# A change to a kernel

A Trainium2 kernel in raw Bass. Each change is traced through the code before it is run; then its result is given, and at the end why.

## The inputs

From the reference program:

~~~python
kernel_name = 'mk_gnn_preln_d4_gnn_r32_72e0b2'
~~~

The reference program's inputs, by name, type and shape:

~~~text
x: float32 [3125, 128]
src: int32 [53125]
dst: int32 [53125]
edge_attr_64: float32 [53125, 64]
edge_type_20: int32 [53125]
edge_weight: float32 [53125]
L0_gnn_W1: float32 [192, 128]
L0_gnn_b1: float32 [128]
L0_gnn_W2: float32 [128, 128]
L0_gnn_b2: float32 [128]
L0_gnn_U1: float32 [256, 128]
L0_gnn_c1: float32 [128]
L0_gnn_U2: float32 [128, 128]
L0_gnn_c2: float32 [128]
L1_gnn_W: float32 [128, 128]
L1_gnn_b: float32 [128]
L1_gnn_bn_gamma: float32 [128]
L1_gnn_bn_beta: float32 [128]
L1_gnn_ln_gamma: float32 [128]
L1_gnn_ln_beta: float32 [128]
L2_gnn_relation_embed: float32 [20, 128]
L3_gnn_qkv_w: float32 [384, 128]
L3_gnn_qkv_b: float32 [384]
L3_gnn_out_w: float32 [128, 128]
L3_gnn_out_b: float32 [128]
~~~

## The kernel

This version passes the check below. Parts that the changes do not touch are left out, as marked.

~~~python
from contextlib import ExitStack, contextmanager
import concourse.bass as bass
# ... lines 3 to 8 stand in the diff
AX = mybir.AxisListType
P = 128
BIG = 1.0e30
PART = 2
PARTS = 10
MSGS = 5
GROUP = 5
PITCH = 136
ROW = 68
def program(nc, x_in, src, dst, attr, etype, eweight, W1, b1, W2, b2, U1, c1, U2, c2, gW, gb, bn_g, bn_b,
            ln_g, ln_b, rel, qkv_w, qkv_b, out_w, out_b, out):
    N, D = x_in.shape
    E, A = attr.shape
    NREL = rel.shape[0]
    WN = 125
    NW = N // WN
    EJ = E // WN
    HEADS = 8
    HD = D // HEADS
    PER_TURN = PART * PARTS
    T = -(-((E + NW * (P - 1)) // P) // PER_TURN) * PER_TURN
    TURNS = T // PER_TURN
    NQ = T // PART
    assert N == NW * WN and E == EJ * WN and D == 128 and A == 64 and NW % 5 == 0
# ... lines 33 to 48 left out
            def sb(name, shape, dt=F32):
                return ctx.enter_context(nc.sbuf_tensor(f"{title}_{name}", shape, dt))
# ... lines 51 to 53 left out
    def pipeline(eng, steps):
        furthest = max(ahead for ahead, _ in steps)
        peeled = -(-furthest // PARTS)
        def straight(parts):
            for at in parts:
                for ahead, f in steps:
                    if 0 <= at + ahead < NQ:
                        f((at + ahead) // PARTS, (at + ahead) % PARTS)
        straight(range(-furthest, 0))
        with eng.Fori(0, TURNS - peeled) as g:
            for p in range(PARTS):
                for ahead, f in steps:
                    f(g + (p + ahead) // PARTS, (p + ahead) % PARTS)
        straight(range((TURNS - peeled) * PARTS, NQ))
# ... lines 68 to 85 left out
    with outer:
        PS = outer.enter_context(nc.psum_tensor("PS", [P, 8 * 512], F32))
        def bank(b, parts, cols, at=0):
            return PS[0:parts, b * 512 + at:b * 512 + at + cols]
# ... lines 90 to 104 left out
        iota1 = keep("iota1", [P, P])
# ... lines 106 to 128 left out
        with stage("places") as (sb, sem):
# ... lines 130 to 134 left out
            keys = sb("keys", [WN, 3, EJ], I32)
            wts = sb("wts", [WN, EJ])
# ... lines 137 to 142 left out
            onehot = sb("onehot", [WN, NW, EJ], BF16)
            cum_all = sb("cum", [P, NW * EJ])
            cum = cum_all[0:WN, :]
            cumw = cum[:, :].rearrange("p (w j) -> p w j", j=EJ)
            kf = H[:, :, :].rearrange("p w d -> p (w d)")[:, 0:5 * EJ].rearrange("p (i j) -> p i j", i=5)
            ki = sb("ki", [WN, EJ], I32)
            place = sb("place", [WN, 2, EJ], I32)
            small = sb("small", [WN, 10, NW])
            smalli = sb("smalli", [WN, 2, NW], I32)
            wcmp = sb("wcmp", [TQ, 4, NW])
# ... lines 153 to 165 stand in the diff
            iota_b = sb("iota_b", [WN, P], BF16)
# ... lines 167 to 176 stand in the diff
            counted, summed = sem("counted"), sem("summed")
            wins, wins_out, wins_in = sem("wins"), sem("wins_out"), sem("wins_in")
            dve_link, placed = sem("dve_link"), sem("placed")
            attr_in = [sem(f"attr_in{h}") for h in range(2)]
# ... lines 181 to 183 left out
            with nc.Block() as block:
                @block.sync
                def _(sp):
                    sp.wait_ge(zero_ready, 1)
                    for i, a in enumerate((dst, src, etype)):
# ... lines 189 to 191 left out
                    z = zeros[:, :].unsqueeze(1).broadcast_to([P, T // ZT, ZT * ROW])
                    sp.dma_start(dst_rows.rearrange("(l g t) c -> l g (t c)", l=P, t=ZT), z).then_inc(zeroed, 16)
                    plain = [(X[:, :, :], by_window(x_in)), (W1a[:, :], W1[0:D, :]), (W1b[:, :], W1[D:D + A, :]),
                             (raw[:, 4, :], W2), (U1a[:, :], U1[0:D, :]), (U1b[:, :], U1[D:2 * D, :]), (U2s[:, :], U2),
                             (gWs[:, :], gW), (raw[:, 3, :], out_w),
                             (b2col[:, :], b2.unsqueeze(1)), (qkvb[:, :], qkv_b.partition_broadcast(WN)),
                             (c1col[:, :], c1.unsqueeze(1)),
                             (raw[:, 0:3, :], qkv_w.rearrange("(i p) d -> p i d", p=P))]
                    plain += [(relraw[32 * i:32 * i + NREL, :], rel) for i in range(3)]
                    plain += [(vecs[:, i, :], a.partition_broadcast(WN)) for i, a in enumerate((gb, bn_g, bn_b, ln_g, ln_b, out_b, b1, c2))]
# ... lines 202 to 207 left out
                    for i, o in enumerate((off_d, off_s)):
# ... lines 209 to 211 left out
                    def load(c):
                        for h, (lo, n) in enumerate(HALF):
                            if not isinstance(c, int):
                                sp.wait_ge(scattered[h], c * (16 * n))
                            sp.dma_start(rowbuf[:, lo:lo + n, 0:A], at[:, bass.ds(c * RING + lo, n), :]).then_inc(attr_in[h], 16)
# ... lines 217 to 223 left out
                def _(pool):
# ... lines 225 to 244 left out
                    def send(c):
                        for h, (lo, n) in enumerate(HALF):
                            pool.wait_ge(staged, c * 2 + (h + 1))
                            pool.sem_inc(staged_seen, 1)
                            pool.wait_ge(attr_in[h], c * 16 + 16)
                            pool.sem_inc(staged_seen, 1)
# ... lines 251 to 258 left out
                def _(act):
                    act.wait_ge(turned, 1)
                    act.copy(qkvT[:, :], bank(0, P, 3 * D)).then_inc(turned_out, 1)
                    act.copy(outT[:, :], bank(1, P, D)).then_inc(turned_out, 1)
                    act.copy(W2T[:, :], bank(1, P, D, D)).then_inc(turned_out, 1)
                    act.wait_ge(turned, 2)
                    act.copy(W2U[:, :], bank(1, P, D, 2 * D))
                    act.copy(b2U[:, :], bank(1, 1, D, 3 * D))
                    act.wait_ge(placed, 1)
                    def put(c):
                        for h, (lo, n) in enumerate(HALF):
                            if not isinstance(c, int):
                                act.wait_ge(scattered[h], c * (16 * n))
                            j = bass.ds(c * RING + lo, n)
                            act.copy(rowbuf[:, lo:lo + n, A:ROW], meta[:, j, 0:4])
                            act.copy(placebuf[:, lo:lo + n], place[:, 0, j]).then_inc(staged, 1)
# ... lines 275 to 278 left out
                def _(pe):
                    pe.wait_ge(consts, 2)
                    for k in range(2):
                        if k == 1:
                            pe.wait_ge(weights_in, 16 * 24)
                            for i in range(3):
                                nc.tensor.transpose(bank(0, P, D, i * D), raw[:, i, :], ident[:, :])
                            for i in (3, 4):
                                last = nc.tensor.transpose(bank(1, P, D, (i - 3) * D), raw[:, i, :], ident[:, :])
                            last.then_inc(turned, 1)
                            pe.wait_ge(turned_out, 3)
                            nc.tensor.matmul(bank(1, P, D, 2 * D), W2T[:, :], U1b[:, :], start=True, stop=True)
                            nc.tensor.matmul(bank(1, 1, D, 3 * D), b2col[:, :], U1b[:, :], start=True, stop=True).then_inc(turned, 1)
                        pe.wait_ge(counted, k + 1)
                        nc.tensor.matmul(bank(2 + k, WN, NW), lower[0:WN, 0:WN], small[:, 1, :], start=True, stop=True)
# ... lines 294 to 310 stand in the diff
                def _(dve):
                    link = Chain(dve, dve_link)
                    v = nc.vector
                    v.memset(relraw[:, :], 0.0)
                    v.memset(zeros[:, :], 0.0).then_inc(zero_ready, 1)
# ... lines 316 to 323 left out
                    kv, hi, lo, fix, acc_place = (kf[:, i, :] for i in range(5))
                    for k in range(2):
                        link(v.tensor_copy(kv, keys[:, k, :]))
                        link(v.tensor_scalar(ki[:, :], kv, 1.0 / WN, None, ALU.mult))
                        link(v.tensor_copy(hi, ki[:, :]))
                        link(v.scalar_tensor_tensor(out=lo, in0=hi, scalar=-float(WN), in1=kv, op0=ALU.mult, op1=ALU.add))
                        for op, bound, sign in ((ALU.is_lt, 0.0, -1.0), (ALU.is_ge, float(WN), 1.0)):
                            link(v.tensor_scalar(fix, lo, bound, sign, op, ALU.mult))
                            link(v.tensor_tensor(hi, hi, fix, ALU.add))
                            link(v.scalar_tensor_tensor(out=lo, in0=fix, scalar=-float(WN), in1=lo, op0=ALU.mult, op1=ALU.add))
                        if k == 0:
                            link(v.tensor_scalar(meta[:, :, 1], lo, 1.0, None, ALU.add))
                        else:
                            link(v.tensor_scalar(fix, lo, 1.0, 32.0, ALU.add, ALU.mult))
                            link(v.tensor_copy(lo, keys[:, 2, :]))
                            link(v.tensor_tensor(fix, fix, lo, ALU.add))
# ... lines 340 to 348 stand in the diff
                        link(last)
                        flat = onehot[:, :, :].rearrange("p w j -> p (w j)")
                        link(v.tensor_tensor_scan(cum[:, :], flat, flat, 0.0, ALU.add, ALU.max))
                        ends, count, tiles, tcum, off = (small[:, i, :] for i in range(5))
                        link(v.tensor_copy(ends, cumw[:, :, EJ - 1]))
                        link(v.tensor_copy(count[:, 0:1], ends[:, 0:1]))
                        v.tensor_tensor(count[:, 1:NW], ends[:, 1:NW], ends[:, 0:NW - 1], ALU.subtract).then_inc(counted, 1)
                        dve.wait_ge(summed, k + 1)
                        total = bank(4 + k, WN, NW)
                        link(v.tensor_scalar(smalli[:, 0, :], total, float(P - 1), None, ALU.add))
                        link(v.tensor_scalar(smalli[:, 1, :], smalli[:, 0, :], 7, None, ALU.arith_shift_right))
# ... lines 360 to 363 left out
                        link(v.tensor_tensor(off, tcum, tiles, ALU.subtract))
                        link(v.tensor_scalar(off, off, float(P), -1.0, ALU.mult, ALU.add))
                        link(v.tensor_tensor(off, off, bank(2 + k, WN, NW), ALU.add))
                        link(v.tensor_tensor(off, off, ends, ALU.subtract))
                        link(v.tensor_tensor(off, off, count, ALU.add))
                        for w in range(NW):
                            last = v.scalar_tensor_tensor(out=cumw[:, w, :], in0=cumw[:, w, :], scalar=off[:, w:w + 1],
                                                          in1=onehot[:, w, :], op0=ALU.add, op1=ALU.mult)
                        link(last)
                        link(v.tensor_reduce(acc_place, cumw.rearrange("p w j -> p j w"), AX.X, ALU.add))
                        link(v.tensor_copy(ki[:, :], acc_place))
                        link(v.tensor_scalar(place[:, k, :], ki[:, :], 7, None, ALU.arith_shift_right))
                        link(v.tensor_copy(fix, place[:, k, :]))
                        link(v.scalar_tensor_tensor(out=lo, in0=fix, scalar=-float(P), in1=acc_place, op0=ALU.mult, op1=ALU.add))
                        if k == 0:
                            link(v.scalar_tensor_tensor(out=place[:, 0, :], in0=lo, scalar=float(T), in1=fix, op0=ALU.mult,
                                                        op1=ALU.add))
                            dve.sem_inc(placed, 1)
                        else:
                            link(v.tensor_copy(codes[:, :, 1], lo))
                            link(v.tensor_scalar(codes[:, :, 0], fix, float(T // 2), None, ALU.subtract))
                            dve.sem_inc(placed, 1)
                        link(v.tensor_tensor(wcmp[:, :, :], tcum[0:TQ, :].unsqueeze(1).broadcast_to([TQ, 4, NW]),
                                             tcol[:, :].unsqueeze(2).broadcast_to([TQ, 4, NW]), ALU.is_le))
# ... lines 388 to 390 left out
                    dve.sem_inc(spots_used, LAG)
                    with dve.Fori(0, CHUNKS) as c:
                        for h, (lo_, n) in enumerate(HALF):
                            v.tensor_copy(smallbuf[:, lo_:lo_ + n, :], codes[:, bass.ds(c * RING + lo_, n), :]).then_inc(codes_in, 1)
                            dve.wait_ge(codes_in, c * 2 + (h + 1))
                            for s in range(lo_, lo_ + n):
# ... lines 397 to 403 stand in the diff
                    dve.wait_ge(consts, 2)
                    v.tensor_copy(ones_b[:, :], ones[:, :])
                    v.tensor_copy(ident_b[:, :], ident[:, :])
                    v.tensor_scalar(ident128[:, :], ident[:, :], float(P), None, ALU.mult)
                    v.tensor_scalar(lane_diag[:, :], ident[:, :], lane[:, 0:1], None, ALU.mult)
                    dve.wait_ge(weights_in, 16 * 24)
                    hi_, rest = relpart[:, 0, :], relpart[:, 1, :]
# ... lines 411 to 421 stand in the diff
                        link(v.tensor_copy(smeta[:, 0:T, i], parti))
        QM = keep("QM", [WN, NW * PITCH])
        qmw = QM[:, :].rearrange("p (w c) -> p w c", c=PITCH)
        QM3 = keep("QM3", [WN, 3, NW * PITCH], BF16)
        qm3w = [QM3[:, i, :].rearrange("p (w c) -> p w c", c=PITCH) for i in range(3)]
        scores = keep("scores", [P, T, HEADS])
        def over_windows(col):
            return col.unsqueeze(2).broadcast_to([WN, NW, D])
        def over_nodes(row):
            return row.unsqueeze(1).broadcast_to([WN, NW, D])
        mean, var, std, rstd = (stat[:, i, :] for i in range(4, 8))
        def normalise(dve, link, squared, rooted, n, src_, eps=1e-5):
# ... lines 434 to 436 left out
            link(v.tensor_tensor(aux[:, :, :], src_, over_windows(mean), ALU.subtract))
# ... lines 438 to 450 left out
        def product(title, source, weight, width, prepare, prepare_root, finish, store, at_end=None):
            with stage(title) as (sb, sem):
# ... lines 453 to 459 left out
                with nc.Block() as block:
                    @block.vector
                    def _(dve):
                        link = Chain(dve, link_sem)
                        prepare(dve, link, squared, rooted)
                        dve.sem_inc(ready, 1)
                        dve.sem_inc(finished, 1)
# ... lines 467 to 483 left out
                    def _(pe):
                        pe.sem_inc(turned, 1)
                        pe.sem_inc(mixed, 1)
# ... lines 487 to 506 left out
        def edge_pass(kind, table, meta, off, name):
            with stage(name) as (sb, sem):
                MW = 2 if meta is tmeta else 4
                gbuf = sb("gbuf", [P, PARTS, PART, 2 * D if kind == "score" else D])
                slot = sb("slot", [P, PARTS, PART], I32)
                mslot = sb("mslot", [P, PARTS, PART, MW])
                if kind != "score":
                    S = sb("S", [P, PARTS, PART, WN])
                    hm = sb("hm", [P, MSGS, PART, PITCH])
                lt = sb("lt", [P, 2, PART, P], BF16 if kind in ("rel", "score", "attend") else F32)
                tmp = sb("tmp", [P, MSGS, PART, D])
                idx_ready, idx_seen, released = sem("idx_ready"), sem("idx_seen"), sem("released")
                landed = [sem(f"landed{p}") for p in range(PARTS)]
                s_ready, turned, turned_out, mixed, used = (sem("s_ready"), sem("turned"), sem("turned_out"),
                                                            sem("mixed"), sem("used"))
                msg_ready, added, made = sem("msg_ready"), sem("added"), sem("made")
                meta_ready = sem("meta_ready")
                index_made, cleared, pe_seen = sem("index_made"), sem("cleared"), sem("pe_seen")
# ... lines 525 to 527 left out
                dl = (lambda p: mslot[:, p, :, 2]) if kind == "rel" else (lambda p: mslot[:, p, :, 1])
# ... lines 529 to 534 left out
                if kind == "rel":
                    toh = sb("toh", [P, PARTS, PART, 3 * 32], BF16)
                if kind in ("score", "attend"):
                    Sb = sb("Sb", [P, PARTS, PART, WN], BF16)
                    product_done = sem("product_done")
                    dsc = sb("dsc", [P, MSGS, PART, HEADS])
                    dmax = sb("dmax", [P, MSGS, PART, HEADS])
                    nodes_ready, shifted = sem("nodes_ready"), sem("shifted")
                    stored = [sem(f"stored{p}") for p in range(PARTS)]
                if kind == "score":
                    G = GROUP * PART
                    R = G * HEADS
                    GROUPS = NQ // GROUP
                    assert PARTS == 2 * GROUP and R <= P and HEADS * T <= 2 * NW * PITCH
                    dsel = sb("dsel", [P, 2, 2, G, HEADS])
# ... lines 550 to 553 left out
                    mrhs = sb("mrhs", [P, 2, G, HEADS + 1])
# ... lines 555 to 559 left out
                    cand = acc[:, :, :].rearrange("p k c -> p (k c)")[:, 0:HEADS * T].rearrange("p (h t) -> p h t", h=HEADS)
                    off_ready, off_spread, link2 = sem("off_ready"), sem("off_spread"), sem("link2")
                    picked, lanes_turned, dl_out, scanned, back = (sem("picked"), sem("lanes_turned"), sem("dl_out"),
                                                                   sem("scanned"), sem("back"))
                    back_out, runs_ready, spread, kept, gap_ready = (sem("back_out"), sem("runs_ready"), sem("spread"),
                                                                     sem("kept"), sem("gap_ready"))
# ... lines 566 to 572 stand in the diff
                landing = 16 * (1 if kind == "attend" else PART)
                def summed_at(p, cols):
                    return PS[0:WN, (p % 2) * 512:(p % 2) * 512 + PART * 256].rearrange("n (k c) -> n k c", k=PART)[:, :, 0:cols]
                def turned_at(p, parts, cols=P):
                    return PS[0:parts, (2 + p % 2) * 512:(2 + p % 2) * 512 + PART * 256].rearrange("n (k c) -> n k c", k=PART)[:, :, 0:cols]
# ... lines 578 to 581 left out
                with nc.Block() as block:
                    @block.gpsimd
                    def _(pool):
                        def gather(g, p):
                            pool.wait_ge(idx_ready, part(g, p) + 1)
                            pool.sem_inc(idx_seen, 1)
                            for k in range(PART):
                                pool.indirect_dma_start(
                                    out=gbuf[:, p, k, :], out_offset=None, in_=table,
                                    in_offset=bass.IndirectOffsetOnAxis(ap=slot[:, p, k:k + 1], axis=0)
                                ).then_inc(landed[p], 16)
                        if table is not None:
                            pipeline(pool, [(0, gather)])
                    @block.sync
                    def _(sp):
                        if kind == "mlp":
                            def fetch(g, p):
                                sp.wait_ge(turned, part(g, p) + 1)
                                sp.wait_ge(meta_ready, part(g, p) + 1)
                                sp.dma_start(rows[:, p, :, :], by_src[:, tile(g, p), :]).then_inc(rows_in[p], 16)
                            pipeline(sp, [(0, fetch)])
                        if kind == "score":
                            def store_v(g, p):
                                sp.wait_ge(landed[p], (g + 1) * landing)
                                sp.dma_start(by_lane(edge_v)[:, tile(g, p), :], gbuf[:, p, :, D:2 * D]).then_inc(stored[p], 16)
                            for p in range(PARTS):
                                sp.sem_inc(stored[p], 16)
# ... lines 609 to 611 left out
                        if kind == "attend":
                            def fetch_v(g, p):
                                sp.wait_ge(msg_ready, part(g, p) + 1)
                                sp.dma_start(gbuf[:, p, :, :], by_lane(edge_v)[:, tile(g, p), :]).then_inc(landed[p], 16)
                            pipeline(sp, [(0, fetch_v)])
                    @block.scalar
                    def _(act):
                        if kind != "gcn":
                            act.sem_inc(turned_out, 2)
                        act.sem_inc(made, MSGS)
                        if AHEAD:
                            act.sem_inc(meta_ready, PARTS)
                        if kind not in ("mlp", "attend"):
                            act.wait_ge(index_made, 1)
                        def pick(g, p):
                            act.wait_ge(rows_free, part(g, p) + 1)
                            if kind == "score":
                                act.wait_ge(stored[p], g * 16 + 16)
                            if kind == "mlp":
# ... lines 631 to 634 left out
                        def pick_meta(g, p):
                            act.wait_ge(released, part(g, p) + 1)
                            if kind == "gcn":
                                act.copy(lanes[:, p, :], meta[:, tile(g, p), 1])
                            m = rows[:, p, :, A:ROW] if kind == "mlp" else meta[:, tile(g, p), :]
                            act.copy(mslot[:, p, :, :], m).then_inc(meta_ready, 1)
                        def evacuate(g, p):
                            q = part(g, p)
                            parts = {"mlp": A, "rel": 96}.get(kind, WN)
                            act.wait_ge(turned, q + (1 + AHEAD))
                            act.wait_ge(mixed, q + 1)
                            act.copy(lt[0:parts, p % 2, :, :], turned_at(p, parts) if kind == "mlp" else turned_b(p, parts)).then_inc(turned_out, 1)
                        def relu(g, p):
                            q = part(g, p)
                            act.wait_ge(used, q + PARTS + 1)
                            act.wait_ge(released, q + PARTS - MSGS + 1)
                            nc.scalar.activation(hm[:, p % MSGS, :, 0:D], tmp[:, p % MSGS, :, :], ACT.Relu)
                            act.copy(hm[:, p % MSGS, :, D], mslot[:, p, :, 2]).then_inc(made, 1)
                        def exponent(g, p):
                            q = part(g, p)
                            act.wait_ge(shifted, q + 1)
                            act.wait_ge(released, q + PARTS - MSGS + 1)
                            nc.scalar.activation(hm[:, p % MSGS, :, D:D + HEADS], dsc[:, p % MSGS, :, :], ACT.Exp,
                                                 scale=float(HD) ** -0.5).then_inc(made, 1)
                        def copy_nodes(g, p):
# ... lines 660 to 665 stand in the diff
                        def pick_scores(g, p):
                            if p % GROUP < GROUP - 1:
                                return
                            n, s = group(g, p), p // GROUP
                            act.wait_ge(released, part(g, p) + PARTS + 1)
# ... lines 671 to 673 left out
                            act.copy(dsel[:, s, 1, :, :], tmeta[:, t, 1].unsqueeze(2).broadcast_to([P, G, HEADS])).then_inc(picked, 1)
                        def evacuate_lanes(g, p):
                            if p % GROUP == GROUP - 1:
                                act.wait_ge(lanes_turned, group(g, p) + 1)
                                act.copy(dlT[:, p // GROUP, :], bank(0, R, P, P)).then_inc(dl_out, 1)
                        def evacuate_maxima(g, p):
                            if p % GROUP == GROUP - 1:
                                act.wait_ge(back, group(g, p) + 1)
                                act.wait_ge(kept, group(g, p) + 1)
                                act.copy(mrhs[:, p // GROUP, :, 0:HEADS],
                                         bank(1, P, R).rearrange("e (t h) -> e t h", t=G)).then_inc(back_out, 1)
                        if kind == "score":
                            act.wait_ge(cleared, 2)
                            act.sem_inc(back_out, 1)
                        if kind == "mlp":
# ... lines 689 to 695 stand in the diff
                        elif kind == "rel":
                            pipeline(act, [(8, pick), (6, pick_meta), (4, evacuate)])
                        else:
                            pipeline(act, [(9, pick_meta), (7, copy_nodes), (6, evacuate), (3, exponent)])
                    @block.tensor
                    def _(pe):
                        pe.sem_inc(mixed, 2)
                        if AHEAD:
                            pe.sem_inc(turned, PARTS)
                        if kind != "score":
                            pe.sem_inc(released, PARTS)
                        if kind == "rel":
                            pe.wait_ge(cleared, 1)
                        def turn(g, p):
                            q = part(g, p)
                            pe.wait_ge(turned_out, q + 1)
                            if kind == "mlp":
                                pe.wait_ge(rows_in[p], g * 16 + 16)
                                pe.sem_inc(pe_seen, 1)
                            else:
                                pe.wait_ge(nodes_ready if kind == "attend" else s_ready, q + 1)
                            for k in range(PART):
                                if kind == "mlp":
                                    last = nc.tensor.transpose(turned_at(p, A)[:, k, :], rows[:, p, k, 0:A], ident[:, :])
                                elif kind == "rel":
                                    last = nc.tensor.transpose(turned_b(p, 96)[:, k, :], toh[:, p, k, :], ident_b[:, :])
                                else:
                                    last = nc.tensor.transpose(turned_b(p, WN)[:, k, :], Sb[:, p, k, :], ident_b[:, :])
                            last.then_inc(turned, 1)
                        def spread_keys(g, p):
                            pe.wait_ge(turned_out, part(g, p) + 1)
                            pe.wait_ge(meta_ready, part(g, p) + 1)
                            for k in range(PART):
                                o = turned_at(p, P)[:, k, :]
                                nc.tensor.matmul(o, lanes[:, p, k:k + 1].broadcast_to([P, P]), ident128[:, :], start=True, stop=False)
                                last = nc.tensor.matmul(o, ones_b[:, :], lane_diag[:, :], start=False, stop=True)
                            last.then_inc(turned, 1)
                        regs = [pe.alloc_register(f"{name}_pe_window{i}") for i in range(MSGS * PART)]
                        def mix(g, p):
                            q = part(g, p)
                            if kind in ("score", "attend") and p % MSGS == 0:
                                pe.load(regs, off[0:1, bass.ds(g * PER_TURN + p * PART, MSGS * PART)])
                            at = [pe.snap(regs[p % MSGS * PART + k], min_val=0, max_val=(NW - 1) * PITCH) for k in range(PART)] if kind in ("score", "attend") else None
                            pe.wait_ge(turned_out, q + 3)
                            pe.wait_ge(used, q + PARTS - 1)
                            for k in range(PART):
                                lhs = lt[:, p % 2, k, :]
                                if kind == "mlp":
                                    last = nc.tensor.matmul(mixed_at(p, P, D)[:, k, :], lhs[0:A, :], W1b[:, :], start=True, stop=True)
                                elif kind == "rel":
                                    last = nc.tensor.matmul(mixed_at(p, P, D)[:, k, :], lhs[0:96, :], relS[:, :], start=True, stop=True)
                                elif kind == "gcn":
                                    last = nc.tensor.matmul(mixed_at(p, P, 2)[:, k, :], lhs, mslot[:, p, k, 0:2], start=True, stop=True)
                                elif kind == "score":
# ... lines 750 to 752 left out
                                else:
                                    last = nc.tensor.matmul(mixed_at(p, P, 3 * HEADS)[:, k, :], lhs[0:WN, :],
                                                            QM3[:, :, bass.ds(at[k] + D, HEADS)], start=True, stop=True)
                            last.then_inc(mixed, 1)
                        def total(g, p):
# ... lines 758 to 773 stand in the diff
                            if p % GROUP < GROUP - 1:
                                return
                            n, s = group(g, p), p // GROUP
                            pe.wait_ge(scanned, n + 1)
                            pe.sem_inc(pe_seen, 1)
                            pe.wait_ge(picked, n + 1)
                            pe.sem_inc(pe_seen, 1)
                            nc.tensor.transpose(bank(0, R, P), dsel[:, s, 0, :, :].rearrange("e t h -> e (t h)"), ident[:, :])
                            nc.tensor.transpose(bank(0, R, P, P), dsel[:, s, 1, :, :].rearrange("e t h -> e (t h)"),
                                                ident[:, :]).then_inc(lanes_turned, 1)
                        def turn_back(g, p):
# ... lines 785 to 788 left out
                            pe.sem_inc(pe_seen, 1)
                            pe.wait_ge(scanned, n + 2)
                            pe.sem_inc(pe_seen, 1)
                            nc.tensor.transpose(bank(1, P, R), best[:, s, :], ident[0:R, 0:R]).then_inc(back, 1)
                        def spread_maxima(g, p):
# ... lines 794 to 796 left out
                            pe.wait_ge(runs_ready, part(g, p) + (1 + 2 * GROUP))
                            for i in range(p % GROUP * PART, (p % GROUP + 1) * PART):
                                last = nc.tensor.matmul(spread_at(p)[:, i * (HEADS + 1):(i + 1) * (HEADS + 1)], S8[:, s, i, :],
                                                        mrhs[:, s, i, :], start=True, stop=True)
                            last.then_inc(spread, 1)
                        if kind == "score":
                            pe.wait_ge(off_ready, 1)
                            nc.tensor.matmul(bank(7, WN, T), ones[0:1, 0:WN], off_f[:, :], start=True, stop=True).then_inc(off_spread, 1)
                        pipeline(pe, {"mlp": [(4, turn), (3, mix), (1, total)], "rel": [(4, turn), (3, mix), (1, total)],
                                      "gcn": [(4, spread_keys), (2, mix), (1, total)], "score": [(14, turn), (13, mix), (10, turn_scores), (7, turn_back), (1, spread_maxima)],
                                      "attend": [(6, turn), (5, mix), (1, total)]}[kind])
                    @block.vector
                    def _(dve):
                        v = nc.vector
                        if kind not in ("mlp", "attend"):
                            v.tensor_copy(index[:, :], meta[:, :, 0]).then_inc(index_made, 1)
                        if kind == "score":
                            v.memset(first[:, :, :], 1.0).then_inc(cleared, 1)
                            v.memset(mrhs[:, :, :, :], 1.0).then_inc(cleared, 1)
# ... lines 816 to 818 left out
                            link(v.tensor_copy(window_of[:, :], bank(7, WN, T)))
# ... lines 820 to 822 left out
                            dve.sem_inc(kept, 2)
                            dve.sem_inc(runs_ready, 2 * GROUP)
                            dve.sem_inc(scanned, 1)
                        else:
                            v.memset(hm[:, :, :, :], 1.0).then_inc(cleared, 1)
                            v.memset(acc[:, :, :], 0.0).then_inc(cleared, 1)
                            dve.sem_inc(added, 4)
                        dve.wait_ge(cleared, 2)
                        if kind != "gcn":
                            dve.sem_inc(used, PARTS)
                        if kind == "gcn":
                            dve.sem_inc(turned_out, 2)
                        if kind == "score":
                            dve.sem_inc(released, PARTS)
                        if kind == "attend":
                            dve.sem_inc(msg_ready, PARTS)
                        def one_hot(g, p):
                            q = part(g, p)
                            dve.wait_ge(released, q + 1)
# ... lines 842 to 854 stand in the diff
                                                       mslot[:, p, :, 1:2].unsqueeze(2).broadcast_to([P, PART, 3, 32]), ALU.is_equal)
                            last.then_inc(s_ready, 1)
                        def sort_tile(g, p):
                            q = part(g, p)
                            dve.wait_ge(turned, q + 1)
                            for k in range(PART):
                                last = v.tensor_scalar(below[:, p, k, :], turned_at(p, P)[:, k, :], mslot[:, p, k, 3:4], 0.0,
                                                       ALU.is_lt, ALU.add, accum_out=rank[:, p % 2, k:k + 1])
# ... lines 863 to 865 left out
                            v.tensor_tensor(lt[:, p % 2, :, :], iota[:, :].unsqueeze(1).broadcast_to([P, PART, P]),
                                            rank[:, p % 2, :].unsqueeze(2).broadcast_to([P, PART, P]),
                                            ALU.is_equal).then_inc(turned_out, 1)
                        def add_gathered(g, p):
                            q = part(g, p)
                            dve.wait_ge(mixed, q + 3)
                            dve.wait_ge(landed[p], (g + 1) * landing)
                            dve.wait_ge(made, q + 1)
                            v.tensor_tensor(tmp[:, p % MSGS, :, :], mixed_at(p, P, D), gbuf[:, p, :, :], ALU.add).then_inc(used, 1)
                        def times_relation(g, p):
                            q = part(g, p)
                            dve.wait_ge(mixed, q + 3)
                            dve.wait_ge(landed[p], (g + 1) * landing)
                            dve.wait_ge(released, q + PARTS - MSGS + 1)
                            v.tensor_tensor(hm[:, p % MSGS, :, 0:D], mixed_at(p, P, D), gbuf[:, p, :, 0:D], ALU.mult).then_inc(used, 1)
                        def score(g, p):
                            q = part(g, p)
                            dve.wait_ge(mixed, q + 3)
                            dve.wait_ge(landed[p], (g + 1) * landing)
                            v.tensor_tensor(tmp[:, p % MSGS, :, :], mixed_at(p, P, D), gbuf[:, p, :, 0:D], ALU.mult).then_inc(used, 1)
                            dve.wait_ge(used, q + PARTS + 1)
                            dve.sem_inc(product_done, 1)
                            v.tensor_reduce(scores[:, tile(g, p), :],
                                            tmp[:, p % MSGS, :, :].rearrange("e k (h d) -> e k h d", h=HEADS),
                                            AX.X, ALU.add).then_inc(released, 1)
                        def join_greatest(g, p):
                            dve.wait_ge(mixed, part(g, p) + 3)
                            v.tensor_reduce(dmax[:, p % MSGS, :, :], mixed_at(p, P, 3 * HEADS).rearrange("e k (i h) -> e k h i", i=3),
                                            AX.X, ALU.add).then_inc(used, 1)
                        def shift(g, p):
                            q = part(g, p)
                            dve.wait_ge(used, q + PARTS + 1)
                            dve.wait_ge(made, q + 1)
                            v.tensor_tensor(dsc[:, p % MSGS, :, :], scores[:, tile(g, p), :], dmax[:, p % MSGS, :, :],
                                            ALU.subtract).then_inc(shifted, 1)
                        def weigh(g, p):
# ... lines 902 to 912 stand in the diff
                        def add_up(g, p):
                            q = part(g, p)
                            if p % MSGS == 0:
                                dve.load(regs, off[0:1, bass.ds(g * PER_TURN + p * PART, MSGS * PART)])
                                at[:] = [dve.snap(r, min_val=0, max_val=(NW - 1) * PITCH) for r in regs]
                            dve.wait_ge(released, q + PARTS + 1)
                            for k in range(PART):
                                dve.wait_ge(added, q * 2 + (k + 3))
                                a = acc[:, k, bass.ds(at[p % MSGS * PART + k], WIDTH)]
                                v.tensor_tensor(a, summed_at(p, WIDTH)[:, k, :], a, ALU.add).then_inc(added, 1)
                        def scan(g, p):
# ... lines 924 to 931 left out
                            v.tensor_tensor_scan(best[:, s, :], reset[:, s, :], bank(0, R, P), 0.0, ALU.add,
# ... lines 933 to 935 left out
                        def run_nodes(g, p):
                            s, t = p // GROUP, slice(p % GROUP * PART, (p % GROUP + 1) * PART)
                            v.tensor_tensor(S8[:, s, t, :], iota1[:, 0:WN].unsqueeze(1).broadcast_to([P, PART, WN]),
                                            dsel[:, s, 1, t, 0].unsqueeze(2).broadcast_to([P, PART, WN]),
                                            ALU.is_equal).then_inc(runs_ready, 1)
                        def keep_best(g, p):
# ... lines 942 to 946 left out
                            v.tensor_scalar(gap[:, s, :], m[:, HEADS, :], 1.0, -1.0, ALU.min, ALU.add).then_inc(gap_ready, 1)
                            dve.wait_ge(gap_ready, n + 1)
                            v.scalar_tensor_tensor(out=cand[:, :, bass.ds(n * G, G)],
                                                   in0=gap[:, s, :].unsqueeze(1).broadcast_to([WN, HEADS, G]),
                                                   scalar=BIG, in1=m[:, 0:HEADS, :], op0=ALU.mult, op1=ALU.add).then_inc(kept, 1)
                        pipeline(dve, {"mlp": [(5, one_hot), (2, add_gathered), (0, add_up)],
                                       "gcn": [(5, one_hot), (3, sort_tile), (0, add_up)],
# ... lines 954 to 1049 left out
        with stage("update1") as (sb, sem):
            link_sem, squared, rooted, summed = sem("link"), sem("squared"), sem("rooted"), sem("summed")
            elu_in, elu_out, col_in, stored, done = sem("elu_in"), sem("elu_out"), sem("col_in"), sem("stored"), sem("done")
            brow = sb("brow", [WN, 4, D])
            with nc.Block() as block:
                @block.vector
                def _(dve):
# ... lines 1057 to 1072 left out
                    v.tensor_scalar(brow[:, 1, :], bank(1, WN, D), 1.0 / N, 1e-5, ALU.mult, ALU.add).then_inc(squared, 1)
# ... lines 1074 to 1085 left out
                    dve.sem_inc(done, 1)
# ... lines 1087 to 1106 left out
        def hop_end(title, last_hop, table_out):
            with stage(title) as (sb, sem):
                link_sem, squared, rooted, stored, done = sem("link"), sem("squared"), sem("rooted"), sem("stored"), sem("done")
                with nc.Block() as block:
                    @block.vector
                    def _(dve):
# ... lines 1113 to 1126 left out
                        dve.sem_inc(done, 1)
# ... lines 1128 to 1195 left out
~~~

## The check

Each version is built for the chip and then run in the instruction-level simulator with its race detector on. The run must end, and the outputs must be finite and agree with the reference within bounds. A version can fail by a data race, a semaphore race, a deadlock, NaN or inf, wrong values, a read of memory that it has not written, or a refusal by the build. The simulator fills memory that was never written with NaN and refuses most reads of bytes that still belong to an earlier tile. The race detector takes semaphore waits and drains, with what follows from them, as order. Queue order serves between TensorE's matmuls and transposes, except in the row-tile case below; on another engine it does not order a compute instruction's write after an earlier compute instruction's read, whatever the distance. It also counts as data races, when nothing orders them, two engines on one PSUM bank and 32-partition quadrant, reads included; two matmuls from different row tiles of one tiling mode into one bank and quadrant; and two Pool instructions in which different Q7 cores both read or both write the same 16 partitions, the cores being counted from each operand's start partition. A wait on an engine's compute instruction covers its earlier compute instructions. Most reads of SBUF or PSUM bytes last written under another tensor's name are refused, padding included.

## Change 1, to the kernel above

~~~diff
--- before.py
+++ after.py
@@ -3,6 +3,7 @@
 from concourse import mybir
 F32 = mybir.dt.float32
 BF16 = mybir.dt.bfloat16
+F16 = mybir.dt.float16
 I32 = mybir.dt.int32
 ALU = mybir.AluOpType
 ACT = mybir.ActivationFunctionType
@@ -153,13 +154,13 @@
             wval = sb("wval", [TQ, 4])
             wvali = sb("wvali", [TQ, 2, 4], I32)
             meta = sb("meta", [WN, EJ, 4])
-            codes = sb("codes", [WN, EJ, 5])
+            codes = sb("codes", [WN, EJ, 4])
             RING = 17
             HALF = [(0, 9), (9, 8)]
             CHUNKS = EJ // RING
             assert CHUNKS * RING == EJ and TQ <= P
             rowbuf = sb("rowbuf", [WN, RING, ROW])
-            smallbuf = sb("smallbuf", [WN, RING, 5])
+            smallbuf = sb("smallbuf", [WN, RING, 4])
             placebuf = sb("placebuf", [WN, RING], I32)
             tiles_b = sb("tiles_b", [WN, T], BF16)
             zeros_b = zeros[0:WN, :].bitcast(BF16)[:, 0:T]
@@ -167,10 +168,10 @@
             hi_b = sb("hi_b", [WN, EJ], BF16)
             SLOTS = HALF[0][1]
             LAG = HALF[1][1]
-            CODE = T + 3 * P
+            CODE = T + 2 * P
             assert T <= 512 and SLOTS * CODE <= NW * EJ and NREL <= 32 and N <= 4096
-            spots = onehot[:, :, :].rearrange("p w j -> p (w j)")[:, 0:SLOTS * CODE].rearrange("p (s c) -> p s c", c=CODE)
-            CODE_BANK = (6, 7, 2)
+            spots = onehot[:, :, :].rearrange("p w j -> p (w j)")[:, 0:SLOTS * CODE].bitcast(F16).rearrange("p (s c) -> p s c", c=CODE)
+            CODE_BANK = (6, 7)
             loaded, zero_ready, zeroed = sem("loaded"), sem("zero_ready"), sem("zeroed")
             const_made, consts = sem("const_made"), sem("consts")
             weights_in, turned, turned_out = sem("weights_in"), sem("turned"), sem("turned_out")
@@ -294,17 +295,17 @@
                         nc.tensor.matmul(bank(4 + k, P, NW), ones[0:WN, :], small[:, 1, :], start=True,
                                          stop=True).then_inc(summed, 1)
                     pe.wait_ge(placed, 2)
-                    for i in range(3):
+                    for i in range(2):
                         nc.tensor.matmul(bank(CODE_BANK[i], P, T), zeros_b[:, 0:P], zeros_b[:, :], start=True, stop=False)
                     with pe.Fori(0, CHUNKS) as c:
                         for s in range(RING):
                             pe.wait_ge(spotted, c * RING + (s + 1))
                             spot = spots[:, s % SLOTS, :]
-                            for i in range(3):
+                            for i in range(2):
                                 last = nc.tensor.matmul(bank(CODE_BANK[i], P, T), spot[:, T + i * P:T + (i + 1) * P],
                                                         spot[:, 0:T], start=False, stop=False)
                             last.then_inc(spots_used, 1)
-                    for i in range(3):
+                    for i in range(2):
                         last = nc.tensor.matmul(bank(CODE_BANK[i], P, T), zeros_b[:, 0:P], zeros_b[:, :], start=False, stop=True)
                     last.then_inc(decoded_in, 1)
                 @block.vector
@@ -340,9 +341,12 @@
                             link(v.tensor_copy(lo, keys[:, 0, :]))
                             link(v.scalar_tensor_tensor(out=fix, in0=fix, scalar=4096.0, in1=lo, op0=ALU.mult, op1=ALU.add))
                             link(v.tensor_copy(place[:, 1, :], fix))
-                            for i, (shift, mask) in enumerate(((16, 255), (8, 255), (0, 255))):
-                                link(v.tensor_scalar(ki[:, :], place[:, 1, :], shift, mask, ALU.arith_shift_right, ALU.bitwise_and))
-                                link(v.tensor_copy(codes[:, :, 2 + i], ki[:, :]))
+                            link(v.tensor_scalar(ki[:, :], place[:, 1, :], 4095, None, ALU.bitwise_and))
+                            link(v.tensor_scalar(codes[:, :, 3], ki[:, :], 2048.0, None, ALU.subtract))
+                            link(v.tensor_scalar(ki[:, :], place[:, 1, :], 12, None, ALU.arith_shift_right))
+                            link(v.tensor_copy(lo, ki[:, :]))
+                            link(v.tensor_scalar(fix, lo, 2048.0, -4097.0, ALU.is_gt, ALU.mult))
+                            link(v.tensor_tensor(codes[:, :, 2], lo, fix, ALU.add))
                         link(v.tensor_copy(hi_b[:, :], hi))
                         for w in range(NW):
                             last = v.tensor_scalar(onehot[:, w, :], hi_b[:, :], wcol[:, w:w + 1], None, ALU.is_equal)
@@ -397,7 +401,7 @@
                                 dve.wait_ge(spots_used, c * RING + (s + 1))
                                 spot = spots[:, s % SLOTS, :]
                                 v.tensor_scalar(spot[:, 0:T], tiles_b[:, :], smallbuf[:, s, 0:1], None, ALU.is_equal)
-                                for i in range(3):
+                                for i in range(2):
                                     last = v.tensor_scalar(spot[:, T + i * P:T + (i + 1) * P], iota_b[:, :], smallbuf[:, s, 1:2],
                                                            smallbuf[:, s, 2 + i:3 + i], ALU.is_equal, ALU.mult)
                                 last.then_inc(spotted, 1)
@@ -411,11 +415,13 @@
                     split_parts(link, relraw[:, :], relS, hi_, rest)
                     code, codei = cum_all[:, 0:T], cum_all[:, T:2 * T].bitcast(I32)
                     parti = cum_all[:, 2 * T:3 * T].bitcast(I32)
+                    partf = cum_all[:, 2 * T:3 * T]
                     dve.wait_ge(decoded_in, 1)
-                    link(v.tensor_copy(code, bank(CODE_BANK[2], P, T)))
-                    for i, unit in ((1, 256.0), (0, 65536.0)):
-                        link(v.scalar_tensor_tensor(out=code, in0=bank(CODE_BANK[i], P, T), scalar=unit, in1=code,
-                                                    op0=ALU.mult, op1=ALU.add))
+                    link(v.tensor_copy(code, bank(CODE_BANK[0], P, T)))
+                    link(v.tensor_scalar(partf, code, 0.0, 4097.0, ALU.is_lt, ALU.mult))
+                    link(v.tensor_tensor(code, code, partf, ALU.add))
+                    link(v.tensor_scalar(code, code, 4096.0, 2048.0, ALU.mult, ALU.add))
+                    link(v.tensor_tensor(code, code, bank(CODE_BANK[1], P, T), ALU.add))
                     link(v.tensor_copy(codei, code))
                     for i, shift, mask in ((0, 0, 4095), (1, 12, 31), (2, 17, 127)):
                         link(v.tensor_scalar(parti, codei, shift, mask, ALU.arith_shift_right, ALU.bitwise_and))
@@ -566,7 +572,7 @@
                     group = lambda g, p: g * 2 + p // GROUP
                     spread_at = lambda p: bank(6 + p // GROUP, WN, G * (HEADS + 1))
                 WIDTH = {"mlp": D + 2, "gcn": D, "rel": D + 1, "attend": D + HEADS}.get(kind)
-                rows_free = {"gcn": released, "score": used, "mlp": used, "rel": used, "attend": msg_ready}[kind]
+                rows_free = {"gcn": msg_ready, "score": used, "mlp": used, "rel": used, "attend": msg_ready}[kind]
                 part = lambda g, p: g * PARTS + p
                 tile = lambda g, p: bass.ds(g * PER_TURN + p * PART, PART)
                 by_src = by_lane(dst_rows)
@@ -660,6 +666,15 @@
                             act.wait_ge(s_ready, part(g, p) + 1)
                             act.wait_ge(turned, part(g, p) + 1)
                             act.copy(Sb[:, p, :, :], S[:, p, :, :]).then_inc(nodes_ready, 1)
+                        def weight_rows(g, p):
+                            q = part(g, p)
+                            act.wait_ge(landed[p], (g + 1) * landing)
+                            act.wait_ge(meta_ready, q + 1)
+                            act.wait_ge(released, q + PARTS - MSGS + 1)
+                            for k in range(PART):
+                                last = nc.scalar.activation(hm[:, p % MSGS, k, 0:D], gbuf[:, p, k, :], ACT.Copy,
+                                                            scale=mslot[:, p, k, 2:3])
+                            last.then_inc(msg_ready, 1)
                         def save_sorted(g, p):
                             act.wait_ge(mixed, part(g, p) + 3)
                             act.copy(tmeta[:, tile(g, p), :], mixed_at(p, P, 2)).then_inc(used, 1)
@@ -689,7 +704,8 @@
                             pipeline(act, [(8, pick), (6, pick_meta), (4, evacuate), (2, relu)])
                         elif kind == "gcn":
                             act.sem_inc(used, PARTS)
-                            pipeline(act, [(8, pick), (6, pick_meta), (2, save_sorted)])
+                            act.sem_inc(msg_ready, PARTS)
+                            pipeline(act, [(8, pick), (6, pick_meta), (3, weight_rows), (2, save_sorted)])
                         elif kind == "score":
                             pipeline(act, [(18, pick), (16, pick_meta), (14, evacuate), (11, pick_scores), (9, evacuate_lanes),
                                            (6, evacuate_maxima)])
@@ -758,16 +774,14 @@
                             q = part(g, p)
                             pe.wait_ge(s_ready, q + 1)
                             pe.wait_ge(added, q * 2 + 2)
-                            if kind == "gcn":
-                                pe.wait_ge(landed[p], (g + 1) * landing)
-                            elif kind == "mlp":
+                            if kind == "mlp":
                                 pe.wait_ge(made, q + MSGS + 1)
                             elif kind == "rel":
                                 pe.wait_ge(used, q + PARTS + 1)
                             else:
                                 pe.wait_ge(msg_ready, q + PARTS + 1)
                             for k in range(PART):
-                                rhs = gbuf[:, p, k, :] if kind == "gcn" else hm[:, p % MSGS, k, 0:WIDTH]
+                                rhs = hm[:, p % MSGS, k, 0:WIDTH]
                                 last = nc.tensor.matmul(summed_at(p, WIDTH)[:, k, :], S[:, p, k, :], rhs, start=True, stop=True)
                             last.then_inc(released, 1)
                         def turn_scores(g, p):
@@ -842,13 +856,8 @@
                             dve.wait_ge(meta_ready, q + (1 + AHEAD))
                             if kind == "mlp":
                                 v.tensor_copy(dmeta[:, tile(g, p), :], mslot[:, p, :, :])
-                            if kind == "gcn":
-                                for k in range(PART):
-                                    last = v.tensor_scalar(S[:, p, k, :], iota1[:, 0:WN], mslot[:, p, k, 1:2],
-                                                           mslot[:, p, k, 2:3], ALU.is_equal, ALU.mult)
-                            else:
-                                last = v.tensor_tensor((Sb if kind == "score" else S)[:, p, :, :], iota1[:, 0:WN].unsqueeze(1).broadcast_to([P, PART, WN]),
-                                                       dl(p).unsqueeze(2).broadcast_to([P, PART, WN]), ALU.is_equal)
+                            last = v.tensor_tensor((Sb if kind == "score" else S)[:, p, :, :], iota1[:, 0:WN].unsqueeze(1).broadcast_to([P, PART, WN]),
+                                                   dl(p).unsqueeze(2).broadcast_to([P, PART, WN]), ALU.is_equal)
                             if kind == "rel":
                                 last = v.tensor_tensor(toh[:, p, :, :].rearrange("e k (c r) -> e k c r", c=3),
                                                        iota[:, 0:32].unsqueeze(1).unsqueeze(1).broadcast_to([P, PART, 3, 32]),
@@ -902,11 +911,10 @@
                             q = part(g, p)
                             dve.wait_ge(made, q + MSGS + 1)
                             dve.wait_ge(landed[p], (g + 1) * landing)
-                            for k in range(PART):
-                                last = v.tensor_tensor(
-                                    hm[:, p % MSGS, k, 0:D].rearrange("e (h d) -> e h d", h=HEADS),
-                                    gbuf[:, p, k, :].rearrange("e (h d) -> e h d", h=HEADS),
-                                    hm[:, p % MSGS, k, D:D + HEADS].unsqueeze(2).broadcast_to([P, HEADS, HD]), ALU.mult)
+                            last = v.tensor_tensor(
+                                hm[:, p % MSGS, :, 0:D].rearrange("e k (h d) -> e k h d", h=HEADS),
+                                gbuf[:, p, :, :].rearrange("e k (h d) -> e k h d", h=HEADS),
+                                hm[:, p % MSGS, :, D:D + HEADS].unsqueeze(3).broadcast_to([P, PART, HEADS, HD]), ALU.mult)
                             last.then_inc(msg_ready, 1)
                         regs = [dve.alloc_register(f"{name}_dve_window{i}") for i in range(MSGS * PART)]
                         at = []
~~~

### Trace

1. The hunks in order.
   - `F16` is added.
   - `codes` and `smallbuf` go from 5 to 4 columns.
   - `CODE` becomes `T + 2 * P`, `spots` becomes an fp16 view of `onehot`, and `CODE_BANK` drops bank 2.
   - The PE decode loops go from 3 to 2.
   - DVE encodes two 12-bit fields in place of three bytes, and `spot` gets two value blocks in place of three.
   - The decode uses `partf`, a float view of the bytes of `parti`.
   - In `edge_pass`, `rows_free` for gcn becomes `msg_ready`.
   - ACT gains `weight_rows`, which writes `hm`, and a start value of `PARTS` on `msg_ready`; its pipeline gains `(3, weight_rows)`.
   - `total` loses the wait on `landed` and reads `hm` for gcn.
   - `one_hot` loses its gcn branch.
   - `weigh` becomes one instruction over both k.

2. Encoding: are the numbers exact? Before the split, `fix` is ((lo+1)*32 + etype)*4096 + dst. Its greatest value is 4031*4096 + 4095 = 16515071, under 2^24. The low field minus 2048 lies in -2048..2047. The high field h lies in 32..4031, and where h > 2048 it becomes h - 4097, which is -2048..-66. fp16 holds every integer up to 2048 in magnitude, so both fields are exact. `hi`, which `hi_b` needs next, is not touched; `lo` and `fix` are rewritten later before they are read.

3. Decoding. `codes[:, :, 2]` is the high field and goes to bank 6; column 3 is the low field and goes to bank 7. DVE copies bank 6, adds 4097 where negative, computes `code*4096 + 2048` and adds bank 7. For h = 4031 the stored value is -66, and -66 + 4097 = 4031. Each step is a `link`, each instruction has at most one PSUM input, and `decoded_in` sits on the last PE matmul, which covers the earlier ones.

4. Empty places: both banks hold 0, so the code becomes 2048 where it used to be 0. Does index 2048 leave the gather table? The passing code needed 9*(T+384) <= NW*EJ with T <= 512, and T is at least about 0.977*EJ + 0.99*NW. With NW = 15 that needs EJ of about 579, which makes T exceed 512. Smaller NW is worse. So NW >= 20, N >= 2500, and row 2048 exists. The part field is 0, which `iota1`, taken as counting from 1, never matches, and `toh` uses etype 0 as before. The padded row is finite and gets a zero row in S.

5. `spots` and the slots. 9*(T+256) is below the old sum, and bf16 to fp16 keeps the size. The bytes belong to `onehot` under one name, and DVE writes all of `spot[:, 0:CODE]` before `spotted`. With `LAG` 8 the slot reused at s = 0 of a new chunk was last used 8 spots earlier; the wait `c * RING + (s + 1)` demands that 7 or fewer remain outstanding. Both matmul operands are fp16; the zero matmuls are bf16 on both sides, accumulating in fp32 PSUM.

6. `weigh`. The operands are [P, 2, 8, 16], three free dims, the same rank that `toh` already uses. Its waits are unchanged and the increment is still one per part.

7. gcn semaphores, counts. `msg_ready` starts at 10 by ACT and all its increments come from ACT. `pick(q)` waits for q+1, so part q-10 has been weighted and `gbuf[p]`, `slot[p]` are free. `total` waits for q+11, so part q is weighted. `weight_rows(q)` waits `landed[p]` at (g+1)*32, both gathers complete, and the next gather on that p cannot be issued before `msg_ready` rises. `released` at q+6 with 10 given means part q-5 has been summed, which frees `hm[q % 5]`. `mslot` rewriting waits on `released`, which follows `msg_ready`, so the new reader is covered.

8. Deadlock? At ACT step n, `weight_rows(n+3)` needs `total(n-2)`. That runs in PE step n-3 and needs `msg_ready` for n-2 (ACT step n-5), `added` from `add_up(n-4)` (DVE step n-4), and a `spread_keys(n+1)` before it, which needs `sort_tile(n-1)` in DVE step n-4 and meta of n+1 from ACT step n-5. `save_sorted(n+2)` needs mix n+2, whose path asks for `weight_rows(n)` and `save_sorted(n)`, both earlier. No cycle appears.

9. `hm` for gcn: who wrote those bytes before ACT does? On DVE, every kind but score runs `v.memset(hm[:, :, :, :], 1.0).then_inc(cleared, 1)`. Until now gcn never used `hm` afterwards. Now ACT writes `hm[:, p % MSGS, k, 0:D]`. Is the memset ordered before that write?

10. ACT's waits up to `weight_rows(0)`, at step -3:
   - `act.wait_ge(index_made, 1)`: the increment is on `v.tensor_copy(index...)`, which DVE issues before the memset. It says nothing of the memset.
   - `pick(0..5)`: `msg_ready` up to 6, met by ACT's own 10.
   - `pick_meta(0..3)`: `released` up to 4, met by `pe.sem_inc(released, PARTS)`. PE gives this at its start; `pe.wait_ge(cleared, 1)` stands only under `kind == "rel"`.
   - `weight_rows(0)`: `landed[0]` at 32 comes from Pool, which waited only on `idx_ready`, gained from ACT; `meta_ready` is ACT's own; `released` at 6 is again PE's start value.
   
   None of these follows `cleared`. `act.wait_ge(cleared, 2)` is under `kind == "score"`.

11. Does a later wait cover it? `save_sorted(0)` at step -2 waits `mixed` at 3, hence `mix(0)`, hence `turned_out` from DVE after `dve.wait_ge(cleared, 2)`. But at step -2 `weight_rows(1)` also stands ahead of `save_sorted`. So parts 0 and 1 write `hm` slots 0 and 1 with no order against the memset; from part 2 on there is order. The other kinds differ: mlp's `relu` waits on `used` from DVE, attend's `exponent` waits on `shifted` from DVE, and rel writes `hm` on DVE. Part of `pick` (631 to 634) is left out; the printed lines show no other wait for gcn. The Trainium skill's overview says engines run independently and are ordered only through semaphores.

12. The rest of the new operands: the Copy activation with a [P,1] scale reads `mslot[:, p, k, 2:3]`, a per-partition pointer in SBUF, which the skill's ScalarE page provides for. `one_hot` reads lane column 1 for gcn, the dl lambda's default, and the weight moves to the rows, so the product is equal.

13. Weighing: the arithmetic of the code split holds and no deadlock shows. In likely timing the memset ends before the first gather lands, so values may even be right, but for this pair the race detector takes only waits and drains, with what follows from them, as order. The first fault is the unordered pair: the DVE memset of `hm` against ACT's `weight_rows(0)` and `(1)` in the gcn pass. The forecast is a data race. The remaining doubt lies in the unseen lines of `pick`.

Verdict before the run: it fails with a data race (chance of passing: 7 in 100).

### Result

The version failed with a data race.

~~~text
RaceCondition: Single-core race (core 0)
WRITE(layer1_hm) without proper synchronization with prior op WRITE(layer1_hm) which is DVE instruction #2695, but this WRITE is only synchronized with DVE instructions through #2694.
Prior Instruction I-4137 : DVE Memset out=[dt.float32@layer1_hm_set:[[1360, 128], [1, 1360]]] mode=Const constant=1065353216  update:S[layer1_cleared]++1
Current Instruction I-3213 : ACT Activation wait:S[layer1_released]>=6 out=[dt.float32@layer1_hm_set:[[1360, 128], [1, 128]]] in=[dt.float32@layer1_gbuf_set:[[2560, 128], [1, 128]], 0, dt.float32@layer1_mslot_set+2:[[80, 128], [1, 1]], 0] func=ActivationFunctionType.Copy 
~~~

## Trying a fix

Steps 9 to 11 found this fault. DVE instruction #2695 is the memset of `layer1_hm` that increments `cleared`; I-3213 is `weight_rows`, whose wait `layer1_released`>=6 is met by PE's start value. A repair can order ACT after `cleared`; the gcn branch alone needs it.

~~~diff
--- before.py
+++ after.py
@@ -705,4 +705,5 @@
                         elif kind == "gcn":
                             act.sem_inc(used, PARTS)
+                            act.wait_ge(cleared, 2)
                             act.sem_inc(msg_ready, PARTS)
                             pipeline(act, [(8, pick), (6, pick_meta), (3, weight_rows), (2, save_sorted)])
~~~

`cleared` reaches 2 only after both DVE memsets, so every `weight_rows` write follows the memset of `hm`. DVE issues the memsets before any wait printed for gcn, so the new wait should not deadlock. No count changes. What remains is a second fault behind this one, in the reuse of `hm` or `gbuf`, or in the new code split; the counts recounted for both favour a pass. Chance of passing: 88 in 100.

The patched version passed the check.

The run confirms that the missing order was the only fault the check met; it was not run on a chip. The patch cures the race but asks for more than needed: the first increment of `cleared` already follows the `hm` memset, and the second adds the `acc` memset. The wait also stands ahead of `pick`, so the first picks are ordered after both memsets too, which the race does not ask for. A wait inside `weight_rows`, before its first write, would leave the first picks free of that order (not run).

## Why change 1 failed

The deciding rule is the check's: the detector takes waits and drains, with what follows from them, as order. A preset count covers earlier compute only as far as the engine that gave it had waited for it or drained, and neither PE nor ACT had waited for the memset by then.

Before the change the gcn `total` read `gbuf`, so in that pass the memset of `hm` met no second user.

On a chip the order is equally missing; the Trainium skill's architecture page calls unsynchronised access to the same memory a real hazard. The roughly 2 µs fixed cost that its DMA page gives would likely let the memset finish first. Harm is therefore possible but unsettled (not run).

The trace in hindsight. Steps 9 to 11 decided it, and they hold: the message repeats the wait of step 10, though not who meets it. Recounted: 4031*4096 + 4095 = 16515071; the `LAG` distance 17 - 9 = 8; `save_sorted(0)` follows `weight_rows(1)` in the same trip, so parts 0 and 1 are exposed and part 2 is not. The run names one write; that part 1 races too is not run. Step 10's "gained from ACT" for `idx_ready`, and the absence of a wait in `pick`, rested partly on left-out lines; the message settles only that neither brings an order after the memset. The pass of the patched version also settles the encoding, `weigh` and deadlock doubts for the simulator.

To carry over. When a change gives a buffer a new writer or reader on another engine, follow that engine's waits for the first parts back past the preset semaphore values, and check that one of them, directly or through what another engine had waited for, comes after the buffer's earlier accesses that conflict with it, its initial memset included.
